# Chunked linear attention with feed-forward, gating and a routed expert mixture

A Trainium2 kernel in raw Bass, and a series of changes to it. Each change is traced through the code, then its result is given.

The kernel runs in blocks: `build` loads weights and computes row statistics, `attend` handles attention, the first feed-forward and expert choice, and `combine` adds the gated, shared and routed parts. In `attend_in` each engine runs its own program over NB sequences of 512 rows, on the tensor, scalar and vector engines with the first and last passes written out and a `Fori` between them. The tensor engine transposes and projects through PSUM banks 4 to 7 and builds state updates, scores and outputs in banks 0 to 3. The scalar and vector engines read the banks, GpSimd adds the rotated halves, and the sync engine stores `xn_t`. Scratch parts and banks are reused between stages, so named semaphores with per-sequence counts order the reuse between engines.

## The inputs

The reference program's inputs, by name, type and shape:

~~~text
L0_attn_x: float32 [16, 512, 128]
L0_attn_w_qkvff: float32 [640, 128]
L0_attn_w_gated: float32 [128, 128]
L0_attn_b_gated: float32 [128]
L0_attn_w_proj: float32 [128, 128]
L0_attn_b_proj: float32 [128]
L0_attn_gn_w: float32 [128]
L0_attn_gn_b: float32 [128]
L0_attn_w_ff: float32 [128, 256]
L0_attn_rms_w: float32 [128]
L0_ffn_gate_weight: float32 [16, 128]
L0_ffn_expert_up: float32 [16, 128, 64]
L0_ffn_expert_down: float32 [16, 64, 128]
L0_ffn_shared_up: float32 [128, 256]
L0_ffn_shared_down: float32 [256, 128]
~~~

## The kernel

This version passes the check below. Parts that the changes do not touch are left out, as marked.

~~~python
from contextlib import ExitStack
import numpy as np
import concourse.bass as bass
from concourse import mybir
P = 128
ALU = mybir.AluOpType
ACT = mybir.ActivationFunctionType
AX = mybir.AxisListType.X
F32 = mybir.dt.float32
F32R = mybir.dt.float32r
F16 = mybir.dt.float16
I32 = mybir.dt.int32
HEADS = 16
HD = 8
GROUPS = 4
CHUNK = 32
T = 512
CHUNKS = T // CHUNK
TILES = T // P
LN_EPS = 1e-5
GN_EPS = 1e-5
EXPERTS = 16
TOP_K = 4
TOPK_GROUP = 2
N_GROUP = 4
ROUTED_SCALING = 2.5
Q, QS, K, KS, V, FF, GATED, SHARED, MOE = 0, 1, 2, 3, 4, 5, 7, 8, 10
N_UP = 18
RMS_BLOCKS = 7
D_MOE, D_SHARED, D_FF, D_PROJ = 0, 8, 10, 12
N_DOWN = 13
N_SPLIT = 10
SCRATCH = 15
XPARTS = 4
PARTS = ((0, 0), (0, 1), (1, 0))
ROUTE_STEPS = 15
FILLER, MARK = -1.0, -3.0
def shape_tables():
    C = P
# ... lines 40 to 71 left out
def wait(engine, semaphore, value):
    if not isinstance(value, int) or value > 0:
        engine.wait_ge(semaphore, value)
class Shared:
    pass
def build(nc, x, w_up, w_down, w_gate, vecs, t_rope, t_state, t_carry, t_causal, t_head,
          t_router, t_ident, out):
    rows = x.shape[0]
    NB = rows // T
    NT = rows // P
    g = Shared()
    with ExitStack() as ctx, ExitStack() as early:
        def sb(name, shape, dt=F32):
            return ctx.enter_context(nc.sbuf_tensor(name, shape, dt))
        def sb_early(name, shape, dt=F32):
            return early.enter_context(nc.sbuf_tensor(name, shape, dt))
        def sem(name):
            return ctx.enter_context(nc.semaphore(name))
# ... lines 90 to 113 left out
        g.banks = ctx.enter_context(nc.psum_tensor("banks", [P, 8, T], F32))
# ... lines 115 to 148 left out
        with nc.Block() as block:
            @block.sync
            def _(sp):
                n = NT // XPARTS
                for i in range(XPARTS):
                    sp.dma_start(seqs[:, i * n:(i + 1) * n, :], x_rows[:, i * n:(i + 1) * n, :]).then_inc(s_x[i], 16)
                sp.dma_start(down_raw, w_down[:, 0:N_SPLIT * P]).then_inc(s_down_raw, 16)
                sp.dma_start(g.down_whole[:], w_down[:, N_SPLIT * P:]).then_inc(s_weights, 16)
                sp.dma_start(g.gate_w[:], w_gate).then_inc(s_weights, 16)
            @block.scalar
            def _(act):
                act.dma_start(vec[:], vecs).then_inc(s_up_raw, 16)
                act.dma_start(up_raw, w_up).then_inc(s_up_raw, 16)
                act.dma_start(rope[:, :, :], t_rope.rearrange("p (n t) -> p n t", n=4)).then_inc(s_rope, 16)
                act.wait_ge(s_fold, 2)
                nc.scalar.copy(up[0][:, :], up_raw).then_inc(s_hi, 1)
                act.wait_ge(s_down_raw, 16)
                nc.scalar.copy(down[0][:, :], down_raw).then_inc(s_hi, 1)
                act.wait_ge(s_var, 2)
                nc.scalar.activation(two_std, two_var, ACT.Sqrt).then_inc(s_std, 1)
            @block.gpsimd
            def _(pool):
                pool.dma_start(causal[:], t_causal).then_inc(s_ctab, 16)
                pool.dma_start(state_mask[:], t_state).then_inc(s_ctab, 16)
                pool.dma_start(carry[:], t_carry).then_inc(s_tables, 16)
                pool.dma_start(head_of[:], t_head).then_inc(s_tables, 16)
                pool.dma_start(ident[:], t_ident).then_inc(s_tables, 16)
                pool.dma_start(router_raw, t_router).then_inc(s_rt, 16)
                nc.gpsimd.memset(vexp[:, :], 0.0).then_inc(s_zero, 1)
                pool.wait_ge(s_amax, 1)
                nc.gpsimd.partition_all_reduce(amax_all, amax, P, bass.bass_isa.ReduceOp.max).then_inc(s_amax_all, 1)
            @block.vector
            def _(dve):
# ... lines 182 to 186 left out
                def statistics(i):
                    dve.wait_ge(s_x[i], 16)
                    per = NT // XPARTS // 8
                    with dve.Fori(i * per, (i + 1) * per) as n:
                        for j in range(8):
                            nc.vector.bn_stats(bn[:, bass.ds(n * 48 + j * 6, 6)],
                                               xn_all[:, bass.ds(n * 8 * P + j * P, P)]).then_inc(s_bn, 1)
                nc.vector.memset(eps[:, :], GN_EPS).then_inc(s_eps, 1)
                statistics(0)
# ... lines 196 to 220 left out
                dve.wait_ge(s_step, steps[0])
                nc.vector.tensor_scalar(causal[:, :], causal[:, :], both, None, ALU.mult).then_inc(s_tab_scaled, 1)
                nc.vector.tensor_scalar(state_mask[:, :], state_mask[:, :], both, None, ALU.mult).then_inc(s_tab_scaled, 1)
                statistics(2)
                dve.wait_ge(s_hi, 1)
# ... lines 226 to 233 left out
                step(nc.vector.tensor_tensor(var_eps, b[:, :, 2], b[:, :, 5], ALU.add))
                nc.vector.tensor_scalar(row_mean[:, :], mean_sum, 0.5, None, ALU.mult).then_inc(s_step, 1)
                steps[0] += 1
                step(nc.vector.scalar_tensor_tensor(mean_gap, mean_gap, 0.25, mean_gap, ALU.mult, ALU.mult))
                nc.vector.scalar_tensor_tensor(var, var_eps, 1.0 / P, mean_gap, ALU.mult, ALU.add).then_inc(s_var, 1)
                dve.wait_ge(s_var, 1)
                nc.vector.tensor_scalar(var_eps, var, LN_EPS, None, ALU.add).then_inc(s_var, 1)
                dve.wait_ge(s_hi, 2)
                nc.vector.tensor_tensor(down[1][:, :], down_raw, down[0][:, :].bitcast(F32), ALU.subtract).then_inc(s_split, 1)
# ... lines 243 to 253 left out
def attend(nc, sem, g):
    with ExitStack() as ctx:
        attend_in(nc, sem, g, lambda name, shape, dt=F32: ctx.enter_context(nc.sbuf_tensor(name, shape, dt)))
def attend_in(nc, sem, g, sb):
    NB, banks, up, down = g.NB, g.banks, g.up, g.down_whole
    xn_all, y_all, skip_all, comb_all, y_var = g.xn_all, g.y_all, g.skip_all, g.comb_all, g.y_var
    ident, rope, vec, vexp = g.ident, g.rope, g.vec, g.vexp
    def part(at, count=1):
        return g.scratch[:, at * T:(at + count) * T]
    xn, xn_t = part(0), part(1)
    ff = part(2, 2)
    cosine, sine = part(4), part(5)
    q_t, k_t = part(6), part(7)
    k_rows, v_rows = part(8), part(9)
    probs = part(10, 4)
    u_in = xs = y_sq = part(14)
    states = sb("states", [P, T])[:, :]
    xs_t = [sb("xs_t_hi", [P, T], F32R)[:, :], sb("xs_t_lo", [P, T], F32R)[:, :]]
    q_16 = sb("q_16", [P, 2, T], F16)
    k_16 = sb("k_16", [P, 2, T], F16)
    k_heads = sb("k_heads", [P, 2, 4 * T], F16)
    SLOTS = EXPERTS + 4
    score = sb("score", [P, TILES * EXPERTS])[:, :]
    pairs = sb("pairs", [P, TILES * N_GROUP, 6])
    sums = sb("sums", [P, TILES, N_GROUP + 6])
    group_marked = sb("group_marked", [P, TILES, N_GROUP + 6])
    small = sb("small", [P, 3, TILES])
    kept = sb("kept", [P, TILES, SLOTS])
    marked = sb("marked", [P, TILES, SLOTS])
    largest = sb("largest", [P, TILES, 8])
    s_norm = sem("a_rows_normed")
    s_norm_s = sem("a_rows_rms_normed")
    s_tr_s = sem("a_xs_transposed")
    s_tr = sem("a_xn_transposed")
    s_xnt = sem("a_xn_t_ready")
    s_xst = sem("a_xs_t_ready")
    s_keep = sem("a_xn_t_kept")
    s_gate = sem("a_logits_ready")
    s_score = sem("a_gate_scores_ready")
    s_route = sem("a_route_step")
    s_filled = sem("a_fillers_set")
    s_ffup = sem("a_ff_up_done")
    s_gelu = sem("a_gelu_ready")
    s_ffdn = sem("a_ff_down_done")
    s_skip = sem("a_skip_kept")
    s_kp = sem("a_k_projected")
    s_kr = sem("a_k_rotated")
    s_kt = sem("a_k_t_ready")
    s_kp16 = sem("a_k_parts")
    s_kl16 = sem("a_k_low_part")
    s_kh = sem("a_k_heads_ready")
    s_qp = sem("a_q_projected")
    s_qr = sem("a_q_rotated")
    s_qt = sem("a_q_t_ready")
    s_qp16 = sem("a_q_high_part")
    s_ql16 = sem("a_q_low_part")
    s_vp = sem("a_v_projected")
    s_vr = sem("a_v_rows_ready")
    s_vx = sem("a_v_expanded")
    s_ktr = sem("a_k_transposed")
    s_krow = sem("a_k_rows_ready")
    s_u = sem("a_updates_done")
    s_um = sem("a_updates_masked")
    s_st = sem("a_states_ready")
    s_sc = sem("a_scores_done")
    s_p = sem("a_probs_ready")
    s_y = sem("a_y_done")
    s_yk = sem("a_y_kept")
    s_ysq = sem("a_y_squared")
    s_yv = sem("a_y_variances")
    s_split, s_weights, s_tables, s_zero = g.s_split, g.s_weights, g.s_tables, g.s_zero
    def split_matmul(out, block, rhs, start=True):
        for i, (a, c) in enumerate(PARTS):
            last = nc.tensor.matmul(out, up[a][:, block * P:(block + 1) * P], rhs[c],
                                    start=start and i == 0, stop=i == 2)
        return last
    with nc.Block() as block:
        @block.sync
        def _(sp):
            with sp.Fori(0, NB) as b:
                wait(sp, s_xnt, b + 1)
                wait(sp, s_norm, b + 1)
                sp.dma_start(xn_all[:, bass.ds(b * T, T)], xn_t).then_inc(s_keep, 16)
            sp.wait_ge(s_keep, 16 * NB)
        @block.tensor
        def _(pe):
            pe.wait_ge(s_split, 3)
            pe.wait_ge(s_weights, 32)
            pe.wait_ge(s_tables, 48)
            def transposes(b):
                wait(pe, s_norm_s, b + 1)
                wait(pe, s_qr, 2 * b)
                for j in range(TILES):
                    last = nc.tensor.transpose(banks[:, 5, j * P:(j + 1) * P], xs[:, j * P:(j + 1) * P], ident[:, :])
                last.then_inc(s_tr_s, 1)
                for j in range(TILES):
                    last = nc.tensor.transpose(banks[:, 4, j * P:(j + 1) * P], xn[:, j * P:(j + 1) * P], ident[:, :])
                last.then_inc(s_tr, 1)
            def feed_forward_up(b, k):
                wait(pe, s_xst, 2 * b + 2)
                wait(pe, s_krow, b)
                wait(pe, s_vr, b)
                split_matmul(banks[:, 6 + k, :], FF + k, xs_t).then_inc(s_ffup, 1)
            def project_k(b, swapped):
                if not swapped:
                    wait(pe, s_xnt, b + 1)
                    split_matmul(banks[:, 4, :], K, xs_t)
                else:
                    split_matmul(banks[:, 5, :], KS, xs_t).then_inc(s_kp, 1)
            def feed_forward_down(b):
                for k in range(2):
                    last = nc.tensor.matmul(banks[:, 6, :], down[:, k * P:(k + 1) * P],
                                            ff[:, k * T:(k + 1) * T], start=k == 0, stop=k == 1)
                last.then_inc(s_ffdn, 1)
            def gate(b):
                wait(pe, s_gelu, 2 * b + 2)
                for j in range(TILES):
                    last = nc.tensor.matmul(banks[:, 7, j * EXPERTS:(j + 1) * EXPERTS], xn_t[:, j * P:(j + 1) * P],
                                            g.gate_w[:, :], start=True, stop=True)
                last.then_inc(s_gate, 1)
            def project_q(b, swapped):
                if not swapped:
                    wait(pe, s_kr, 2 * b + 2)
                    split_matmul(banks[:, 4, :], Q, xs_t)
                else:
                    split_matmul(banks[:, 5, :], QS, xs_t).then_inc(s_qp, 1)
            def project_v(b):
                wait(pe, s_score, b + 1)
                for j in range(TILES):
                    for i, (a, c) in enumerate(PARTS):
                        last = nc.tensor.matmul(banks[:, 7, j * P:(j + 1) * P], xs_t[a][:, j * P:(j + 1) * P],
                                                up[c][:, V * P:(V + 1) * P], start=i == 0, stop=i == 2)
                last.then_inc(s_vp, 1)
            def k_by_rows(b):
                wait(pe, s_kt, b + 1)
                wait(pe, s_skip, b + 1)
                for j in range(TILES):
                    last = nc.tensor.transpose(banks[:, 6, j * P:(j + 1) * P], k_t[:, j * P:(j + 1) * P], ident[:, :])
                last.then_inc(s_ktr, 1)
            def wait_for_state_updates(b):
                wait(pe, s_krow, b + 1)
                wait(pe, s_vr, b + 1)
                wait(pe, s_yk, b)
            def state_updates(b):
                for j in range(TILES):
                    for c in range(4):
                        for h in range(GROUPS):
                            rows = slice(32 * c, 32 * c + 32)
                            cols = slice(j * P + 32 * h, j * P + 32 * h + 32)
                            last = nc.tensor.matmul(banks[32 * h:32 * h + 32, c, 32 * j:32 * j + 32],
                                                    k_rows[rows, cols], v_rows[rows, cols], start=True, stop=True)
                last.then_inc(s_u, 1)
            def scores(b, groups):
                wait(pe, s_kh, b + 1)
                wait(pe, s_qp16, b + 1)
                wait(pe, s_ql16, b + 1)
                wait(pe, s_um, b + 1)
                for h in groups:
                    for n in range(CHUNKS):
                        rows, cols = slice(32 * h, 32 * h + 32), slice(CHUNK * n, CHUNK * n + CHUNK)
                        for i, (a, c) in enumerate(PARTS):
                            last = nc.tensor.matmul(banks[:, h, cols], k_heads[rows, a, n * P:(n + 1) * P],
                                                    q_16[rows, c, cols], start=i == 0, stop=i == 2)
                    last.then_inc(s_sc, 1)
            def outputs_of_chunks(b, groups):
                wait(pe, s_st, b + 1)
                wait(pe, s_vx, b + 1)
                for h in groups:
                    wait(pe, s_p, 4 * b + h + 1)
                    for n in range(CHUNKS):
                        j, c = n // 4, n % 4
                        nc.tensor.matmul(banks[32 * c:32 * c + 32, h, 32 * j:32 * j + 32],
                                         probs[:, h * T + CHUNK * n:h * T + CHUNK * n + CHUNK],
                                         vexp[:, n * P + 32 * h:n * P + 32 * h + 32],
                                         start=j == 0, stop=n == 0, skip_group_check=True)
            def outputs_of_states(b, groups):
                st = states.rearrange("p (e n) -> p e n", n=CHUNKS)
                for n in range(1, CHUNKS):
                    j, c = n // 4, n % 4
                    for h in groups:
                        rows = slice(32 * h, 32 * h + 32)
                        last = nc.tensor.matmul(banks[32 * c:32 * c + 32, h, 32 * j:32 * j + 32],
                                                q_t[rows, CHUNK * n:CHUNK * n + CHUNK], st[rows, :, n - 1],
                                                start=False, stop=True, skip_group_check=True)
                return last
            transposes(0)
            feed_forward_up(0, 0)
            feed_forward_up(0, 1)
            project_k(0, False)
            project_k(0, True)
            gate(0)
            feed_forward_down(0)
            project_q(0, False)
            project_q(0, True)
            project_v(0)
            k_by_rows(0)
            transposes(1)
            def body(b, last=False):
                feed_forward_up(b + 1, 0)
                wait_for_state_updates(b)
                feed_forward_up(b + 1, 1)
                state_updates(b)
                project_k(b + 1, False)
                scores(b, (0,))
                project_k(b + 1, True)
                scores(b, (1,))
                gate(b + 1)
                scores(b, (2,))
                feed_forward_down(b + 1)
                scores(b, (3,))
                outputs_of_chunks(b, (0, 1))
                project_q(b + 1, False)
                outputs_of_states(b, (0, 1))
                project_q(b + 1, True)
                outputs_of_chunks(b, (2, 3))
                project_v(b + 1)
                if not last:
                    transposes(b + 2)
                k_by_rows(b + 1)
                outputs_of_states(b, (2, 3)).then_inc(s_y, 1)
            body(0)
            with pe.Fori(1, NB - 2) as b:
                body(b)
            body(NB - 2, True)
            wait_for_state_updates(NB - 1)
            pe.wait_ge(s_qr, 2 * NB)
            nc.tensor.transpose(banks[:, 5, 0:P], xn[:, 0:P], ident[:, :])
            state_updates(NB - 1)
            scores(NB - 1, range(GROUPS))
            outputs_of_chunks(NB - 1, range(GROUPS))
            outputs_of_states(NB - 1, range(GROUPS)).then_inc(s_y, 1)
        @block.scalar
        def _(act):
            vx = vexp[:, :].rearrange("p (j c g h e) -> p j c g h e", j=TILES, c=4, g=GROUPS, h=4)
            vr = v_rows.rearrange("p (j g h e) -> p j g h e", j=TILES, g=GROUPS, h=4)
            def norm_s(b):
                wait(act, s_norm, b + 1)
                wait(act, s_tr, b)
                wait(act, s_st, b - 1)
                for j in range(TILES):
                    last = nc.scalar.activation(xs[:, j * P:(j + 1) * P], xn[:, j * P:(j + 1) * P], ACT.Copy,
                                                scale=g.row_rms[:, bass.ds(b * TILES + j, 1)])
                last.then_inc(s_norm_s, 1)
            def x_by_channels(b):
                wait(act, s_tr_s, b + 1)
                wait(act, s_vp, b)
                nc.scalar.copy(xs_t[0], banks[:, 5, :]).then_inc(s_xst, 1)
                wait(act, s_tr, b + 1)
                wait(act, s_keep, b * 16)
                wait(act, s_gate, b)
                wait(act, s_skip, b)
                nc.scalar.copy(xn_t, banks[:, 4, :]).then_inc(s_xnt, 1)
            def gelu(b):
                wait(act, s_ffdn, b)
                for k in range(2):
                    wait(act, s_ffup, 2 * b + k + 1)
                    nc.scalar.activation(ff[:, k * T:(k + 1) * T], banks[:, 6 + k, :], ACT.Gelu).then_inc(s_gelu, 1)
            def gate_scores(b):
                wait(act, s_gate, b + 1)
                wait(act, s_route, b * ROUTE_STEPS)
                nc.scalar.activation(score, banks[:, 7, 0:TILES * EXPERTS], ACT.Sigmoid).then_inc(s_score, 1)
            def high_part_k(b):
                wait(act, s_kt, b + 1)
                wait(act, s_kh, b)
                nc.scalar.copy(k_16[:, 0, :], k_t).then_inc(s_kp16, 1)
            def high_part_q(b):
                wait(act, s_qt, b + 1)
                wait(act, s_sc, 4 * b)
                nc.scalar.copy(q_16[:, 0, :], q_t).then_inc(s_qp16, 1)
            def rows_of_v(b):
                wait(act, s_vp, b + 1)
                wait(act, s_u, b)
                nc.scalar.copy(v_rows, banks[:, 7, :]).then_inc(s_vr, 1)
            def rows_of_k(b):
                wait(act, s_ktr, b + 1)
                wait(act, s_u, b)
                nc.scalar.copy(k_rows, banks[:, 6, :]).then_inc(s_krow, 1)
            def expand_v(b):
                wait(act, s_vr, b + 1)
                wait(act, s_y, b)
                for h in range(4):
                    for c in range(4):
                        last = nc.scalar.copy(vx[32 * h:32 * h + 32, :, c, :, h, :], vr[32 * c:32 * c + 32, :, :, h, :])
                last.then_inc(s_vx, 1)
            def keep_y(b):
                wait(act, s_y, b + 1)
                nc.scalar.copy(y_all[:, bass.ds(b * T, T)].rearrange("p (j g e) -> p j g e", j=TILES, g=GROUPS),
                               banks[:, 0:4, 0:P].rearrange("p g (j e) -> p j g e", j=TILES)).then_inc(s_yk, 1)
            def wait_for_square(b, last=False):
                wait(act, s_yk, b + 1)
                wait(act, s_tr, NB if last else b + 3)
            def square_y(b):
                nc.scalar.activation(y_sq, y_all[:, bass.ds(b * T, T)], ACT.Square).then_inc(s_ysq, 1)
            act.wait_ge(s_zero, 1)
            norm_s(0)
            x_by_channels(0)
            gelu(0)
            gate_scores(0)
            high_part_k(0)
            high_part_q(0)
            rows_of_v(0)
            rows_of_k(0)
            norm_s(1)
            x_by_channels(1)
            def body(b, last=False):
                gelu(b + 1)
                expand_v(b)
                gate_scores(b + 1)
                high_part_k(b + 1)
                if not last:
                    norm_s(b + 2)
                rows_of_v(b + 1)
                if not last:
                    x_by_channels(b + 2)
                rows_of_k(b + 1)
                keep_y(b)
                wait_for_square(b, last)
                high_part_q(b + 1)
                square_y(b)
            body(0)
            with act.Fori(1, NB - 2) as b:
                body(b)
            body(NB - 2, True)
            expand_v(NB - 1)
            keep_y(NB - 1)
            wait_for_square(NB - 1, True)
            square_y(NB - 1)
        @block.vector
        def _(dve):
            row_mean, row_rstd = g.row_mean, g.row_rstd
            def norm_rows(b):
                wait(dve, s_tr, b)
                for j in range(TILES):
                    tile = xn_all[:, bass.ds(b * T + j * P, P)]
                    mean = row_mean[:, bass.ds(b * TILES + j, 1)]
                    last = nc.vector.tensor_scalar(xn[:, j * P:(j + 1) * P], tile, mean,
                                                   row_rstd[:, bass.ds(b * TILES + j, 1)], ALU.subtract, ALU.mult)
                last.then_inc(s_norm, 1)
            def split_x(b):
                wait(dve, s_xst, 2 * b + 1)
                nc.vector.tensor_tensor(xs_t[1], banks[:, 5, :], xs_t[0].bitcast(F32), ALU.subtract).then_inc(s_xst, 1)
            def rotate(b, s_projected, s_rotated, at):
                wait(dve, s_projected, b + 1)
                if at == 0:
                    wait(dve, s_kt, b + 1)
                else:
                    wait(dve, s_qt, b)
                nc.vector.tensor_tensor(cosine, banks[:, 4, :], rope[:, at, :], ALU.mult).then_inc(s_rotated, 1)
                nc.vector.tensor_tensor(sine, banks[:, 5, :], rope[:, at + 1, :], ALU.mult).then_inc(s_rotated, 1)
            def expand_k(b):
                wait(dve, s_kp16, b + 1)
                wait(dve, s_kl16, b + 1)
                wait(dve, s_sc, 4 * b)
                heads = k_heads[:, :, :].rearrange("p w (n h s) -> p (w n) h s", h=4, s=CHUNK)
                k_chunks = k_16[:, :, :].rearrange("p w (n s) -> p (w n) s", s=CHUNK)
                for h in range(4):
                    last = nc.vector.tensor_scalar(heads[:, :, h, :], k_chunks, g.head_of[:, h:h + 1], None, ALU.mult)
                last.then_inc(s_kh, 1)
            def keep_skip(b):
                wait(dve, s_ffdn, b + 1)
                wait(dve, s_xnt, b + 1)
                nc.vector.scalar_tensor_tensor(skip_all[:, bass.ds(b * T, T)], banks[:, 6, :], vec[:, 4:5], xn_t,
                                               ALU.add, ALU.add).then_inc(s_skip, 1)
            def carry_states(b):
# ... lines 618 to 624 left out
                wait(dve, s_um, b + 1)
                wait(dve, s_y, b)
                nc.vector.tensor_tensor_scan(states, g.carry[:, :], u_in, 0.0, ALU.mult, ALU.add).then_inc(s_st, 1)
            def mask_scores(b, groups):
                for h in groups:
                    wait(dve, s_sc, 4 * b + h + 1)
                    wait(dve, s_y, b)
                    nc.vector.tensor_tensor(probs[:, h * T:(h + 1) * T].rearrange("p (n t) -> p n t", t=CHUNK),
                                            banks[:, h, :].rearrange("p (n t) -> p n t", t=CHUNK),
                                            g.causal[:, :].unsqueeze(1).broadcast_to([P, CHUNKS, CHUNK]),
                                            ALU.mult).then_inc(s_p, 1)
            def variances(b):
                wait(dve, s_ysq, b + 1)
                nc.vector.tensor_reduce(y_var[:, bass.ds(b * (TILES * HEADS), TILES * HEADS)],
                                        y_sq.rearrange("p (h e) -> p h e", e=HD), AX, ALU.add).then_inc(s_yv, 1)
            def choose_experts(b, steps, part):
                def step(instruction):
                    instruction.then_inc(s_route, 1)
                    steps[0] += 1
                    dve.wait_ge(s_route, b * ROUTE_STEPS + steps[0])
                total, inverse, tiny = (small[:, i, :] for i in range(3))
                def mark(values, marked, width, count):
                    nc.vector.memset(tiny, 1e-20)
                    for j in range(TILES):
                        last = nc.vector.max(largest[:, j, :], values[:, j, 0:width])
                    step(last)
                    step(nc.vector.memset(largest[:, :, count:8], FILLER))
                    nc.vector.memset(tiny, 1e-20)
                    for j in range(TILES):
                        last = nc.vector.match_replace(marked[:, j, :], largest[:, j, :], values[:, j, :], MARK)
                    step(last)
                if part == 0:
                    wait(dve, s_score, b + 1)
                    s4 = score.rearrange("p (g e) -> p g e", e=4)
                    nc.vector.tensor_tensor(pairs[:, :, 0:3], s4[:, :, 0:3], s4[:, :, 1:4], ALU.add)
                    nc.vector.tensor_tensor(pairs[:, :, 3:5], s4[:, :, 0:2], s4[:, :, 2:4], ALU.add)
                    step(nc.vector.tensor_tensor(pairs[:, :, 5:6], s4[:, :, 0:1], s4[:, :, 3:4], ALU.add))
                    step(nc.vector.tensor_reduce(sums[:, :, 0:N_GROUP],
                                                 pairs[:, :, :].rearrange("p (t g) e -> p t g e", g=N_GROUP), AX, ALU.max))
                    mark(sums, group_marked, 8, TOPK_GROUP)
                    step(nc.vector.tensor_scalar(sums[:, :, 0:N_GROUP], group_marked[:, :, 0:N_GROUP],
                                                 MARK / 2 + FILLER / 2, None, ALU.is_lt))
                    step(nc.vector.tensor_tensor(kept[:, :, 0:EXPERTS].rearrange("p t (g e) -> p t g e", e=4),
                                                 score.rearrange("p (t g e) -> p t g e", g=N_GROUP, e=4),
                                                 sums[:, :, 0:N_GROUP].unsqueeze(3).broadcast_to([P, TILES, N_GROUP, 4]),
                                                 ALU.mult))
                else:
                    mark(kept, marked, EXPERTS, TOP_K)
                    chosen = kept[:, :, 0:EXPERTS]
                    step(nc.vector.scalar_tensor_tensor(chosen, marked[:, :, 0:EXPERTS], MARK / 2 + FILLER / 2,
                                                        score.rearrange("p (t e) -> p t e", e=EXPERTS), ALU.is_lt, ALU.mult))
                    step(nc.vector.tensor_reduce(total, chosen, AX, ALU.add))
                    step(nc.vector.tensor_tensor(total, total, tiny, ALU.add))
                    step(nc.vector.reciprocal(inverse, total))
                    step(nc.vector.scalar_tensor_tensor(
                        comb_all[:, bass.ds(b * (TILES * EXPERTS), TILES * EXPERTS)].rearrange("p (t e) -> p t e", e=EXPERTS),
                        chosen, ROUTED_SCALING, inverse.unsqueeze(2).broadcast_to([P, TILES, EXPERTS]), ALU.mult, ALU.mult))
                    assert steps[0] == ROUTE_STEPS, steps[0]
# ... lines 683 to 688 left out
            dve.wait_ge(s_filled, 2)
            rotate(0, s_kp, s_kr, 2)
            keep_skip(0)
            rotate(0, s_qp, s_qr, 0)
            expand_k(0)
            steps = [0]
            choose_experts(0, steps, 0)
# ... lines 696 to 698 left out
            def body(b, last=False):
                steps = [0]
                carry_states(b)
                mask_scores(b, (0, 1))
                rotate(b + 1, s_kp, s_kr, 2)
                if not last:
                    norm_rows(b + 2)
                mask_scores(b, (2,))
                choose_experts(b + 1, steps, 0)
                mask_scores(b, (3,))
                expand_k(b + 1)
                keep_skip(b + 1)
                rotate(b + 1, s_qp, s_qr, 0)
                if not last:
                    split_x(b + 2)
                choose_experts(b + 1, steps, 1)
                variances(b)
            body(0)
            with dve.Fori(1, NB - 2) as b:
                body(b)
            body(NB - 2, True)
            carry_states(NB - 1)
            mask_scores(NB - 1, range(GROUPS))
            variances(NB - 1)
        @block.gpsimd
        def _(pool):
            def sum_k(b):
                wait(pool, s_kr, 2 * b + 2)
                wait(pool, s_ktr, b)
                wait(pool, s_kl16, b)
# ... lines 729 to 732 left out
            def sum_q(b):
                wait(pool, s_qr, 2 * b + 2)
                wait(pool, s_y, b)
                nc.gpsimd.tensor_tensor(q_t, cosine, sine, ALU.add).then_inc(s_qt, 1)
                wait(pool, s_qp16, b + 1)
# ... lines 738 to 745 left out
def combine(nc, sem, g):
    with ExitStack() as ctx:
        combine_in(nc, sem, g, lambda name, shape, dt=F32: ctx.enter_context(nc.sbuf_tensor(name, shape, dt)))
def combine_in(nc, sem, g, sb):
# ... lines 750 to 753 left out
    def buffers(name, count, dt=F32):
        return [sb(f"{name}{i}", [P, T], dt)[:, :] for i in range(count)]
# ... lines 756 to 764 left out
    N_MOE, N_SH = 8, 2
    N_BLK = N_MOE + N_SH
    U, B, O, G, YT, CT = 0, 2, 4, 5, 6, 7
# ... lines 768 to 794 left out
    s_out = sem("c_out_stored")
    def sequences(engine, body, end=None):
        body(0, True)
        body(1, False)
# ... lines 799 to 802 left out
    with nc.Block() as block:
        @block.sync
        def _(sp):
            def body(b, first):
                if not first:
                    wait(sp, s_res, b)
                sp.dma_start(x_in.rearrange("p (j c) -> p j c", c=P), x_rows[:, bass.ds(b * TILES, TILES), :]
                             ).then_inc(s_xin, 16)
            sequences(sp, body)
        @block.gpsimd
        def _(pool):
# ... lines 814 to 822 left out
            def body(b, first):
                low_part(b, 0)
                low_part(b, 1)
                wait(pool, s_gs, b + 1)
                wait(pool, s_yt, b + 1)
                if not first:
                    wait(pool, s_pr, b)
                nc.gpsimd.tensor_tensor(y_gated, gated, y_t, ALU.mult).then_inc(s_yg, 1)
                for k in range(2, N_BLK):
                    low_part(b, k)
                    if k == 5 and not first:
                        store(b - 1)
            sequences(pool, body, store)
            pool.wait_ge(s_out, 16 * NB)
        @block.tensor
        def _(pe):
            pe.wait_ge(s_zero, 1)
            def by_rows(b):
# ... lines 841 to 843 left out
                last.then_inc(s_bt, 1)
            def split_matmul(out, block, rhs):
                for i, (a, c) in enumerate(PARTS):
                    last = nc.tensor.matmul(out, up[a][:, block * P:(block + 1) * P], rhs[c], start=i == 0, stop=i == 2)
                return last
            def block_up(b, k):
                wait(pe, s_silu, b * N_BLK + k - 1)
                split_matmul(banks[:, U + k % 2, :], SHARED + k, x_t).then_inc(s_up, 1)
            def spread(b, first, m):
                if not (first and m < 2):
                    wait(pe, s_h, b * N_MOE + m - 1)
                nc.tensor.matmul(banks[:, B + m % 2, :], router[:, m * P:(m + 1) * P], comb_t,
                                 start=True, stop=True).then_inc(s_bc, 1)
            def block_down(b, k):
                wait(pe, s_lo, b * N_BLK + k + 1)
# ... lines 859 to 864 left out
            def last_blocks(b):
                block_down(b, N_BLK - 1)
            def body(b, first):
                wait(pe, s_xhi, b + 1)
                wait(pe, s_xlo, b + 1)
                block_up(b, 0)
                if not first:
                    block_down(b - 1, N_BLK - 2)
                block_up(b, 1)
                wait(pe, s_cp, 2 * b + 2)
                if not first:
                    wait(pe, s_res, b - 1)
                for j in range(TILES):
                    last = nc.tensor.transpose(banks[0:2 * EXPERTS, CT, j * P:(j + 1) * P],
                                               comb_parts[:, j * 2 * EXPERTS:(j + 1) * 2 * EXPERTS], ident[:, :])
                last.then_inc(s_ct, 1)
                if not first:
                    last_blocks(b - 1)
                    wait(pe, s_tot, b)
                split_matmul(banks[:, G, :], GATED, x_t).then_inc(s_gp, 1)
                block_up(b, 2)
                wait(pe, s_ctr, b + 1)
                spread(b, first, 0)
                wait(pe, s_yn, b + 1)
                if not first:
                    wait(pe, s_yt, b)
                for j in range(TILES):
                    last = nc.tensor.transpose(banks[:, YT, j * P:(j + 1) * P], yn[:, j * P:(j + 1) * P], ident[:, :])
                last.then_inc(s_ytr, 1)
                block_up(b, 3)
                spread(b, first, 1)
                if not first:
                    wait(pe, s_g, b)
                block_down(b, 0)
                if not first:
                    by_rows(b - 1)
                for k in range(4, N_BLK):
                    block_up(b, k)
                    block_down(b, k - 3)
                    spread(b, first, k - 2)
                    if k == 7:
                        wait(pe, s_yg, b + 1)
                        nc.tensor.matmul(banks[:, G, :], g.down_whole[:, 2 * P:3 * P], y_gated,
                                         start=True, stop=True).then_inc(s_pr, 1)
                block_down(b, N_BLK - 3)
            def end(b):
# ... lines 911 to 915 left out
        def _(act):
# ... lines 917 to 927 left out
            def high_part(b, k):
# ... lines 929 to 932 left out
                wait(act, s_dn, b * N_BLK + k - 4)
                nc.scalar.copy(hidden_hi[k % 5], hidden[k % 2]).then_inc(s_hi, 1)
            def silu_of_sum(b):
                wait(act, s_dn, b * N_BLK + N_BLK)
                wait(act, s_prod, b)
                nc.scalar.activation(silu_ffn, banks[:, O, :], ACT.Silu).then_inc(s_g, 1)
            def body(b, first):
                wait(act, s_up, b * N_BLK)
                wait(act, s_gp, b)
                nc.scalar.copy(x_t[0], xn_all[:, bass.ds(b * T, T)]).then_inc(s_xhi, 1)
                if not first:
                    high_part(b - 1, N_BLK - 1)
                block_silu(b, first, 0)
                block_silu(b, first, 1)
                high_part(b, 0)
                wait(act, s_ct, b + 1)
                wait(act, s_bc, b * N_MOE)
                nc.scalar.copy(comb_t[0:2 * EXPERTS, :], banks[0:2 * EXPERTS, CT, :]).then_inc(s_ctr, 1)
                high_part(b, 1)
                if not first:
                    silu_of_sum(b - 1)
                wait(act, s_gp, b + 1)
                wait(act, s_yg, b)
                nc.scalar.activation(gated, banks[:, G, :], ACT.Silu, bias=vec[:, 3:4]).then_inc(s_gs, 1)
                block_silu(b, first, 2)
                wait(act, s_ytr, b + 1)
                nc.scalar.activation(y_t, banks[:, YT, :], ACT.Identity, bias=vec[:, 2:3], scale=vec[:, 1:2]).then_inc(s_yt, 1)
                for k in range(3, N_BLK):
                    block_silu(b, first, k)
                    high_part(b, k - 1)
            def end(b):
                high_part(b, N_BLK - 1)
                silu_of_sum(b)
            sequences(act, body, end)
        @block.vector
        def _(dve):
# ... lines 969 to 981 left out
            def body(b, first):
                wait(dve, s_xhi, b + 1)
                nc.vector.tensor_tensor(x_t[1], xn_all[:, bass.ds(b * T, T)], x_t[0].bitcast(F32),
                                        ALU.subtract).then_inc(s_xlo, 1)
                comb = comb_all[:, bass.ds(b * (TILES * EXPERTS), TILES * EXPERTS)].rearrange("p (j e) -> p j e", j=TILES)
                wait(dve, s_ct, b)
                nc.vector.tensor_copy(comb_halves[:, :, 0, :].bitcast(F32R), comb).then_inc(s_cp, 1)
                wait(dve, s_cp, 2 * b + 1)
                nc.vector.tensor_tensor(comb_halves[:, :, 1, :].bitcast(F32R), comb, comb_halves[:, :, 0, :],
                                        ALU.subtract).then_inc(s_cp, 1)
                wait(dve, s_yn, b)
                nc.vector.reciprocal(y_rstd, y_std[:, bass.ds(b * (TILES * HEADS), TILES * HEADS)]).then_inc(s_rstd, 1)
                wait(dve, s_rstd, b + 1)
                wait(dve, s_ytr, b)
                nc.vector.tensor_tensor(yn.rearrange("p (h e) -> p h e", e=HD),
                                        y_all[:, bass.ds(b * T, T)].rearrange("p (h e) -> p h e", e=HD),
                                        y_rstd.unsqueeze(2).broadcast_to([P, TILES * HEADS, HD]), ALU.mult).then_inc(s_yn, 1)
                if not first:
                    multiply(b - 1)
                for m in range(N_MOE):
                    k = m + N_SH
                    wait(dve, s_silu, b * N_BLK + k + 1)
                    wait(dve, s_bc, b * N_MOE + m + 1)
                    wait(dve, s_lo, b * N_BLK + k - 1)
                    nc.vector.tensor_tensor(hidden[k % 2], act_out[m % 2], banks[:, B + m % 2, :],
                                            ALU.mult).then_inc(s_h, 1)
                    if m == 2 and not first:
                        residual(b - 1)
                    if m == 6:
                        wait(dve, s_pr, b + 1)
                        wait(dve, s_prod, b)
                        nc.vector.tensor_tensor(total, banks[:, G, :], skip_all[:, bass.ds(b * T, T)],
                                                ALU.add).then_inc(s_tot, 1)
            def end(b):
                multiply(b)
                residual(b)
            sequences(dve, body, end)
def kernel(**inputs):
# ... lines 1020 to 1024 left out
    C = 128
# ... lines 1026 to 1038 left out
    args = [nc.dram_tensor(k, v.shape, _mybir.dt.from_np(v.dtype), kind="ExternalInput").ap() for k, v in arrays.items()]
    out = nc.dram_tensor("out", arrays["x"].shape, _mybir.dt.from_np(_np.dtype("float32")), kind="ExternalOutput").ap()
# ... lines 1041 to 1044 left out
~~~

## The check

Each version is built for the chip and then run in the instruction-level simulator with its race detector on. The run must end, and the outputs must be finite and agree with the reference within bounds. A version can fail by a data race (a PSUM bank conflict among them), a semaphore race, a deadlock, NaN or inf, wrong values, a read of memory that it has not written, or a refusal by the build. The simulator fills memory that was never written with NaN and refuses most reads of bytes that still belong to an earlier tile.

## Change 1, to the kernel above

~~~diff
--- before.py
+++ after.py
@@ -319,7 +319,6 @@
     s_p = sem("a_probs_ready")
     s_y = sem("a_y_done")
     s_yk = sem("a_y_kept")
-    s_ysq = sem("a_y_squared")
     s_yv = sem("a_y_variances")
     s_split, s_weights, s_tables, s_zero = g.s_split, g.s_weights, g.s_tables, g.s_zero
     def split_matmul(out, block, rhs, start=True):
@@ -341,13 +340,13 @@
             pe.wait_ge(s_weights, 32)
             pe.wait_ge(s_tables, 48)
             def transposes(b):
-                wait(pe, s_norm_s, b + 1)
+                wait(pe, s_norm, b + 1)
                 wait(pe, s_qr, 2 * b)
                 for j in range(TILES):
+                    nc.tensor.transpose(banks[:, 4, j * P:(j + 1) * P], xn[:, j * P:(j + 1) * P], ident[:, :])
+                wait(pe, s_norm_s, b + 1)
+                for j in range(TILES):
                     last = nc.tensor.transpose(banks[:, 5, j * P:(j + 1) * P], xs[:, j * P:(j + 1) * P], ident[:, :])
-                last.then_inc(s_tr_s, 1)
-                for j in range(TILES):
-                    last = nc.tensor.transpose(banks[:, 4, j * P:(j + 1) * P], xn[:, j * P:(j + 1) * P], ident[:, :])
                 last.then_inc(s_tr, 1)
             def feed_forward_up(b, k):
                 wait(pe, s_xst, 2 * b + 2)
@@ -393,7 +392,7 @@
             def wait_for_state_updates(b):
                 wait(pe, s_krow, b + 1)
                 wait(pe, s_vr, b + 1)
-                wait(pe, s_yk, b)
+                wait(pe, s_yk, 2 * b)
             def state_updates(b):
                 for j in range(TILES):
                     for c in range(4):
@@ -449,10 +448,10 @@
             k_by_rows(0)
             transposes(1)
             def body(b, last=False):
+                wait_for_state_updates(b)
                 feed_forward_up(b + 1, 0)
-                wait_for_state_updates(b)
+                state_updates(b)
                 feed_forward_up(b + 1, 1)
-                state_updates(b)
                 project_k(b + 1, False)
                 scores(b, (0,))
                 project_k(b + 1, True)
@@ -467,10 +466,10 @@
                 project_q(b + 1, True)
                 outputs_of_chunks(b, (2, 3))
                 project_v(b + 1)
+                outputs_of_states(b, (2, 3)).then_inc(s_y, 1)
                 if not last:
                     transposes(b + 2)
                 k_by_rows(b + 1)
-                outputs_of_states(b, (2, 3)).then_inc(s_y, 1)
             body(0)
             with pe.Fori(1, NB - 2) as b:
                 body(b)
@@ -495,13 +494,12 @@
                                                 scale=g.row_rms[:, bass.ds(b * TILES + j, 1)])
                 last.then_inc(s_norm_s, 1)
             def x_by_channels(b):
-                wait(act, s_tr_s, b + 1)
-                wait(act, s_vp, b)
-                nc.scalar.copy(xs_t[0], banks[:, 5, :]).then_inc(s_xst, 1)
                 wait(act, s_tr, b + 1)
                 wait(act, s_keep, b * 16)
                 wait(act, s_gate, b)
                 wait(act, s_skip, b)
+                wait(act, s_vp, b)
+                nc.scalar.copy(xs_t[0], banks[:, 5, :]).then_inc(s_xst, 1)
                 nc.scalar.copy(xn_t, banks[:, 4, :]).then_inc(s_xnt, 1)
             def gelu(b):
                 wait(act, s_ffdn, b)
@@ -535,15 +533,14 @@
                     for c in range(4):
                         last = nc.scalar.copy(vx[32 * h:32 * h + 32, :, c, :, h, :], vr[32 * c:32 * c + 32, :, :, h, :])
                 last.then_inc(s_vx, 1)
-            def keep_y(b):
+            def keep_y(b, last=False):
                 wait(act, s_y, b + 1)
+                y_b = banks[:, 0:4, 0:P].rearrange("p g (j e) -> p j g e", j=TILES)
                 nc.scalar.copy(y_all[:, bass.ds(b * T, T)].rearrange("p (j g e) -> p j g e", j=TILES, g=GROUPS),
-                               banks[:, 0:4, 0:P].rearrange("p g (j e) -> p j g e", j=TILES)).then_inc(s_yk, 1)
-            def wait_for_square(b, last=False):
-                wait(act, s_yk, b + 1)
+                               y_b).then_inc(s_yk, 1)
                 wait(act, s_tr, NB if last else b + 3)
-            def square_y(b):
-                nc.scalar.activation(y_sq, y_all[:, bass.ds(b * T, T)], ACT.Square).then_inc(s_ysq, 1)
+                nc.scalar.activation(y_sq.rearrange("p (j g e) -> p j g e", j=TILES, g=GROUPS),
+                                     y_b, ACT.Square).then_inc(s_yk, 1)
             act.wait_ge(s_zero, 1)
             norm_s(0)
             x_by_channels(0)
@@ -556,8 +553,8 @@
             norm_s(1)
             x_by_channels(1)
             def body(b, last=False):
+                expand_v(b)
                 gelu(b + 1)
-                expand_v(b)
                 gate_scores(b + 1)
                 high_part_k(b + 1)
                 if not last:
@@ -566,18 +563,14 @@
                 if not last:
                     x_by_channels(b + 2)
                 rows_of_k(b + 1)
-                keep_y(b)
-                wait_for_square(b, last)
+                keep_y(b, last)
                 high_part_q(b + 1)
-                square_y(b)
             body(0)
             with act.Fori(1, NB - 2) as b:
                 body(b)
             body(NB - 2, True)
             expand_v(NB - 1)
-            keep_y(NB - 1)
-            wait_for_square(NB - 1, True)
-            square_y(NB - 1)
+            keep_y(NB - 1, True)
         @block.vector
         def _(dve):
             row_mean, row_rstd = g.row_mean, g.row_rstd
@@ -634,7 +627,7 @@
                                             g.causal[:, :].unsqueeze(1).broadcast_to([P, CHUNKS, CHUNK]),
                                             ALU.mult).then_inc(s_p, 1)
             def variances(b):
-                wait(dve, s_ysq, b + 1)
+                wait(dve, s_yk, 2 * b + 2)
                 nc.vector.tensor_reduce(y_var[:, bass.ds(b * (TILES * HEADS), TILES * HEADS)],
                                         y_sq.rearrange("p (h e) -> p h e", e=HD), AX, ALU.add).then_inc(s_yv, 1)
             def choose_experts(b, steps, part):
@@ -706,9 +699,9 @@
                 mask_scores(b, (2,))
                 choose_experts(b + 1, steps, 0)
                 mask_scores(b, (3,))
-                expand_k(b + 1)
                 keep_skip(b + 1)
                 rotate(b + 1, s_qp, s_qr, 0)
+                expand_k(b + 1)
                 if not last:
                     split_x(b + 2)
                 choose_experts(b + 1, steps, 1)
~~~

The change transposes xn before xs and counts both on s_tr, squares y from PSUM inside keep_y with both steps counted on s_yk, and reorders several calls. Two things are to be checked: whether every wait on s_yk, now raised twice per sequence, covers both reads of banks 0 to 3, and whether transposes has read xs before keep_y writes y_sq over it.

`keep_y(b, last)` reads banks 0 to 3 twice on the scalar engine, with `nc.scalar.copy` and with `ACT.Square`, and each read carries `.then_inc(s_yk, 1)`. After sequence b the count is 2b + 2. The next writer, `state_updates(b + 1)`, stands behind `wait_for_state_updates(b + 1)`, whose `wait(pe, s_yk, 2 * b)` then asks for 2b + 2, the full count of sequence b. `variances(b)` waits for `2 * b + 2`, the square itself. Both reads are covered.

`xs` and `y_sq` are both `part(14)`. `transposes(b + 2)` puts its one increment on the last transpose of `xs`, and matmuls complete in program order (the Trainium skill, "TensorE: Matmul & The Clock Gate"), so `s_tr` at b + 3 means that `xs` has been read. The square waits for `b + 3`, or `NB` in the last body.

That count is reachable. `norm_s(b + 2)` precedes `keep_y(b)` on the scalar engine, and `rotate(b + 1, s_qp, s_qr, 0)` raises `s_qr` to 2b + 4 without needing `keep_y(b)`. The moved `expand_v(b)` asks for `s_y` at b, which `keep_y(b - 1)` has already seen.

Verdict: it passes the check.

Result: the version passed the check.

## Change 2, to the kernel above

~~~diff
--- before.py
+++ after.py
@@ -467,6 +467,7 @@
                 project_q(b + 1, True)
                 outputs_of_chunks(b, (2, 3))
                 project_v(b + 1)
+                outputs_of_states(b, (2, 3)).then_inc(s_y, 1)
                 if not last:
                     transposes(b + 2)
                 k_by_rows(b + 1)
~~~

The change adds a call of outputs_of_states(b, (2, 3)) that increments s_y after project_v(b + 1), and leaves the call at the end of body in place. Two things are to be checked: whether banks 2 and 3 receive each product of q_t and states exactly once, and whether the count on s_y matches what expand_v, keep_y, carry_states and sum_q wait for.

`outputs_of_states` issues its matmuls with `start=False`, so each call adds to what `outputs_of_chunks` left in the banks. With the added line, groups 2 and 3 run twice in every `body`, 30 matmuls each time, and banks 2 and 3 receive the products twice. That fault of value would show only in outputs compared after the run.

Each `body` now raises `s_y` by 2, while the waits count 1 per sequence. In `body(0)` the added call takes `s_y` to 1. `sum_q(1)` waits for `s_y` at 1 and `s_qr` at 4, and `transposes(2)` waits for the same `s_qr` count. Both counts therefore stand before those transposes complete, and GpSimd is free to write `q_t` for sequence 1.

The tensor engine still has eight transposes, the four of `k_by_rows(1)` and then the old call ahead of it. That call's first matmul, group 2 with n = 1, reads `q_t` of sequence 0. The count that `sum_q(1)` waited for was reached before this read, so nothing orders the write after it: a data race on `q_t`, met during the run.

Verdict: it fails with a data race.

Result: the version failed with a data race.

~~~text
RaceCondition: Single-core race (core 0)
WRITE(scratch) without proper synchronization with prior op READ(scratch) which is PE instruction #485, but this WRITE is only synchronized with PE instructions through #472.
Prior Instruction I-1170 :  PE Matmult out=[dt.float32@banks_set+132096:[[4096, 32], [1, 32]]] in=[dt.float32@states_set+32768:[[512, 32], [16, 32]], dt.float32@scratch_set+494624:[[7680, 32], [1, 32]]] start_tensor_calc=False stop_tensor_calc=True tile_size=(32, 32) tile_position=(64, 32) 
Current Instruction I-3429 :  PL TensorTensor wait:S[a_y_done]>=R[Pool_Pool___fori_3409_i_snap_3412] out=[dt.float32@scratch_set+3072:[[7680, 128], [1, 512]]] in=[dt.float32@scratch_set+2048:[[7680, 128], [1, 512]], dt.float32@scratch_set+2560:[[7680, 128], [1, 512]]] op=AluOpType.add  update:S[a_q_t_ready]++1
~~~

## Change 3, on top of change 1

~~~diff
--- before.py
+++ after.py
@@ -283,8 +283,7 @@
     largest = sb("largest", [P, TILES, 8])
     s_norm = sem("a_rows_normed")
     s_norm_s = sem("a_rows_rms_normed")
-    s_tr_s = sem("a_xs_transposed")
-    s_tr = sem("a_xn_transposed")
+    s_tr = sem("a_transposed")
     s_xnt = sem("a_xn_t_ready")
     s_xst = sem("a_xs_t_ready")
     s_keep = sem("a_xn_t_kept")
@@ -553,8 +552,8 @@
             norm_s(1)
             x_by_channels(1)
             def body(b, last=False):
+                gelu(b + 1)
                 expand_v(b)
-                gelu(b + 1)
                 gate_scores(b + 1)
                 high_part_k(b + 1)
                 if not last:
~~~

The change removes the semaphore s_tr_s, gives s_tr a new name string, and puts gelu(b + 1) before expand_v(b) in the scalar engine's body. Two things are to be checked: whether gelu(b + 1) can get its s_ffup counts without anything that expand_v(b) signals, and whether no instruction still waits on or increments s_tr_s.

`gelu(b + 1)` waits for `s_ffdn` at b + 1, raised by `feed_forward_down(b)` before this pass, and for `s_ffup` at 2b + 3 and 2b + 4. The two `feed_forward_up(b + 1, k)` calls raise those, with only `state_updates(b)` between them. They stand behind `s_krow` and `s_vr` at b + 1, `s_yk` at 2b and `s_xst` at 2b + 4. The scalar engine's share comes from `rows_of_k(b)`, `rows_of_v(b)`, `keep_y(b - 1)` and `x_by_channels(b + 1)`, all earlier in its program. `expand_v(b)` raises only `s_vx`, and its waiter `outputs_of_chunks` comes after both feed-forward groups. So `gelu(b + 1)` needs nothing from `expand_v(b)`, whose own waits, `s_vr` at b + 1 and `s_y` at b, are unaffected by the swap.

In the version it starts from, `transposes` ends in the single `last.then_inc(s_tr, 1)` and `x_by_channels` opens with `wait(act, s_tr, b + 1)`. The former increment of `s_tr_s` and the wait on it are already gone there, so its creation had no user left. `s_tr` keeps its variable and its counts; only the label differs.

Verdict: it passes the check.

Result: the version passed the check.
